# A change to a kernel

A Trainium2 kernel in Tile for eight cores. Each change is traced through the code before it is run; then its result is given, and at the end why.

## The reference

~~~python
import numpy as np
import jax
import jax.numpy as jnp
def _softmax(x, axis=-1):
    return jax.nn.softmax(x, axis=axis)
def _gelu(x):
    return jax.nn.gelu(x, approximate=True)
def _silu(x):
    return jax.nn.silu(x)
def _sigmoid(x):
    return jax.nn.sigmoid(x)
def _layernorm(x, axis=-1, eps=1e-05):
    m = jnp.mean(x, axis=axis, keepdims=True)
    v = jnp.var(x, axis=axis, keepdims=True)
    return (x - m) / jnp.sqrt(v + eps)
def _scatter_add(tgt, idx, src, axis=0):
    return tgt.at[idx].add(src)
def _segment_sum(src, seg, n):
    return jax.ops.segment_sum(src, seg, n)
kernel_name = 'mk_adj_preln_d1_adj_r2_1bcdfb'
def setup_float32(seed: int=0):
    np.random.seed(seed)
    _w = jnp.asarray
    def _rec_inputs():
        import jax
        import jax.numpy as jnp
        _gk = jax.random.key(0)
        x = 7.22e-05 + 1 * jax.random.normal(jax.random.fold_in(_gk, 1), (64, 128, 1024), jnp.float32)
        _a = jax.random.bernoulli(jax.random.fold_in(_gk, 2), 0.015625, (128, 128))
        _a = jnp.logical_or(_a, jnp.swapaxes(_a, -1, -2))
        _a = jnp.logical_or(_a, jnp.eye(128, dtype=bool))
        _af = _a.astype(jnp.float32)
        _af = _af * jax.random.uniform(jax.random.fold_in(_gk, 3), (128, 128), jnp.float32, 0.05, 0.27663)
        adj = _af
        return (x, adj)
    x, adj = _rec_inputs()
    def _L0_gnn_setup():
        import jax, jax.numpy as jnp
        import numpy as np
        N, B, T = (1024, 16, 128)
        key = jax.random.key(0)
        k1, k2, k3, k4 = jax.random.split(key, 4)
        x = jax.random.normal(k1, (B, T, N), dtype=jnp.float32)
        weight = jax.random.normal(k2, (T, T), dtype=jnp.float32) * (1.0 / np.sqrt(T))
        bias = jax.random.normal(k3, (T,), dtype=jnp.float32) * 0.01
        u = jax.random.uniform(k4, (N * N, 2), dtype=jnp.float32, minval=1e-06, maxval=1.0 - 1e-06)
        gumbel = -jnp.log(-jnp.log(u))
        return {'x': x, 'weight': weight, 'bias': bias, 'gumbel': gumbel}
    _L0_gnn_all = _L0_gnn_setup()
    _L0_gnn_in = {k: v for k, v in _L0_gnn_all.items() if k in ('bias', 'gumbel')}
    del _L0_gnn_all
    return {'x': x, 'adj': adj, 'L0_gnn_bias': _L0_gnn_in['bias'], 'L0_gnn_gumbel': _L0_gnn_in['gumbel']}
def reference_float32(x, adj, L0_gnn_bias, L0_gnn_gumbel):
    import jax
    import jax.numpy as jnp
    def _L0_gnn_ref(x, weight, bias, gumbel):
        import jax, jax.numpy as jnp
        import numpy as np
        N, B, T = (1024, 16, 128)
        xp = jnp.transpose(x, (2, 0, 1))
        n = xp.shape[0]
        xs = jax.lax.stop_gradient(xp)
        x_avg = xs.mean(axis=1)
        x_norm = x_avg / jnp.maximum(jnp.linalg.norm(x_avg, axis=-1, keepdims=True), 1e-12)
        sim = (x_norm @ x_norm.T + 1.0) * 0.5
        sim_flat = sim.reshape(-1)
        score0 = sim_flat + gumbel[:, 0]
        score1 = 1.0 - sim_flat + gumbel[:, 1]
        adj = (score0 > score1).astype(xp.dtype).reshape(n, n)
        adj_sym = jnp.clip(adj + adj.T, 0.0, 1.0)
        nmask = jnp.clip(adj_sym + jnp.eye(n, dtype=xp.dtype), 0.0, 1.0)
        common = nmask @ nmask.T
        max_common = common.max()
        valid = adj_sym * (common > 1.0).astype(xp.dtype) > 0
        struct = jnp.where(valid, common / max_common * common, 0.0)
        W = adj * struct
        deg = W.sum(axis=0)
        dinv = jnp.where(deg > 0, deg ** (-0.5), 0.0)
        Wn = dinv[:, None] * W * dinv[None, :]
        xw = jnp.einsum('nbt,to->nbo', xp, weight)
        out = jnp.einsum('sd,sbt->dbt', Wn, xw) + bias
        return jnp.transpose(out, (1, 2, 0))
    h = jnp.maximum(_layernorm(x, axis=-1), 0.0)
    x = x + _L0_gnn_ref(h, adj, L0_gnn_bias, L0_gnn_gumbel)
    return x
_drawn_inputs = setup_float32
def setup_float32(seed=0):
    import zlib
    import numpy as np
    out = dict(_drawn_inputs(seed))
    spreads = {}
    factors = {'L0_gnn_bias': 6.086, 'L0_gnn_gumbel': 8.0}
    for name, (base, spread) in spreads.items():
        noise = np.random.default_rng([zlib.crc32(name.encode()), seed]).standard_normal(out[name].shape)
        drawn = base * np.exp(spread * noise) if base else spread * noise
        out[name] = jnp.asarray(drawn.astype(out[name].dtype))
    for name, factor in factors.items():
        out[name] = (out[name] * factor).astype(out[name].dtype)
    return out
def setup_inputs():
    return {k: jnp.asarray(v).astype(jnp.bfloat16) for k, v in setup_float32(0).items()}
def reference(**inputs):
    out = reference_float32(**{k: v.astype(jnp.float32) for k, v in inputs.items()})
    return jax.tree.map(lambda v: v.astype(jnp.bfloat16), out)
~~~

## The kernel

This version passes the check below.

~~~python
import numpy as np
from concourse import mybir, bass
from concourse.libnrt import PhysicalAddress, get_dma_mask_from_physical, logical_to_physical_core_id
F32 = mybir.dt.float32
BF = mybir.dt.bfloat16
F16 = mybir.dt.float16
OP = mybir.AluOpType
AF = mybir.ActivationFunctionType
GROUPS = [list(range(8))]
BIG = 3.0e38
MAGIC = 1.5 * 2.0 ** 23
def input_shard_spec():
    return {"x": (("core_a", "core_b", "hbm"), None, None)}
def routes(arm):
    me = arm.logical % 8
    base = arm.logical - me
    phys = [logical_to_physical_core_id(base + r, arm.node_id_4, trn_type="TRN2") for r in range(8)]
    mask = get_dma_mask_from_physical(phys[me], phys[0])
    return me, PhysicalAddress.from_phys(phys[0], node_id=arm.node_id_4), mask
def kernel(tc, ins, outs):
    nc = tc.nc
    x, w, bias, gum = ins["x"], ins["adj"], ins["L0_gnn_bias"], ins["L0_gnn_gumbel"]
    out = outs[0]
    V, S, G, T = nc.vector, nc.scalar, nc.gpsimd, nc.tensor
    eye = np.eye(128, dtype=np.float32)
    idtab = nc.inline_tensor(eye)
    idctab = nc.inline_tensor(eye * np.float32(1.0 / 64e-12))
    negtab = nc.inline_tensor(eye * np.float32(-BIG))
    pid_sp, pid_v = nc.sync.partition_id(), nc.vector.partition_id()
    NP = 4
    NS = 5
    pcs = [slice(256 * p, 256 * p + 256) for p in range(NP)]
    with tc.sbuf_pool(name="sb", bufs=1) as P:
        X = P.tile([128, 8, 1024], BF, name="X")
        RECV = P.tile([128, 7, 8, 1024], BF, name="RECV")
        XW = P.tile([128, 8, 8, 128], BF, name="XW")
        WALL = P.tile([128, 8, 1024], BF, name="WALL")
        XR = P.tile([128, 2, 8, 64], BF, name="XR")
        XNALL = P.tile([128, 8, 128], BF, name="XNALL")
        DGA = P.tile([128, 8, 8], F32, name="DGA")
        NMW = RECV[:, 2, :, 0:512]
        NMALL = NMW.bitcast(F16)
        HX = P.tile([128, 3, 1024], BF, name="HX")
        H = [RECV[:, 6, b, :] for b in range(5)] + [HX[:, b, :] for b in range(3)]
        def scratch(slot, kb, n, dt):
            v = RECV[:, slot - 1, :, :].rearrange("p u n -> p (u n)")[:, 512 * kb:512 * kb + n * (2 if dt is F32 else 1)]
            return v.bitcast(dt) if dt is not BF else v
        early = tc.psum_pool(name="ps", bufs=1)
        PP = early.__enter__()
        n_ps = [0]
        def bank(tag, w=512, bufs=1):
            n_ps[0] += 1
            return PP.tile([128, w], F32, name=f"ps{n_ps[0]}", tag=tag, bufs=bufs)
        def ps():
            return bank("r", 1024, 2)
        Q0, Q1, H1 = slice(0, 256), slice(256, 512), slice(512, 1024)
        chunks = [(q, u) for q in (Q0, Q1, H1) for u in range(8)]
        groups = [((0,), 1, 4), ((0,), 4, 8), ((1,), 1, 4), ((1,), 4, 8)]
        groups += [(g, 1, 8) for g in ((2,), (3,), (4,), (5,), (6, 7), (8, 9), (10, 11, 12), (13, 14, 15), (16,), (17,), (18, 19), (20, 21), (22, 23))]
        groups = [(*g, k) for k, g in enumerate(groups)]
        with tc.manual_schedule(), tc.collective(replica_groups=GROUPS, shared_outs=[t[:] for t in (RECV, WALL, XR, XNALL, DGA)], sems=5 + NS + 4 + len(groups)) as cc:
            s_xr0, s_xr1, s_xn, s_d, s_loc = cc.sems[:5]
            s_n, s_w, s_out = cc.sems[5:5 + NS], cc.sems[5 + NS:9 + NS], cc.sems[9 + NS:]
            wsb = P.tile([128, 128], BF, name="wsb")
            idf = P.tile([128, 128], F32, name="idf")
            bsb = P.tile([128, 1], BF, name="bsb")
            grow = scratch(6, 0, 2048, BF).rearrange("p (j two) -> p j two", two=2)
            gcol = scratch(6, 4, 2048, BF).rearrange("p (c j two) -> p c j two", c=8, two=2)
            g3 = gum[:, :].rearrange("(i j) two -> i j two", j=1024)
            idc = P.tile([128, 128], F32, name="idc")
            negI = P.tile([128, 128], F32, name="negI")
            for h in range(2):
                nc.sync.dma_start(out=X[:, 0, 512 * h:512 * h + 512], in_=x[0, :, 512 * h:512 * h + 512])
            for b in range(1, 8):
                nc.sync.dma_start(out=X[:, b, :], in_=x[b, :, :])
                if b == 1:
                    nc.sync.dma_start(out=idf[:], in_=idtab[:, :])
                    nc.sync.dma_start(out=wsb[:], in_=w[:, :])
            nc.sync.dma_start(out=gcol, in_=g3[:, bass.ds(pid_sp * 128, 128), :].rearrange("(c p) j two -> p c j two", p=128))
            nc.sync.dma_start(out=grow, in_=g3[bass.ds(pid_sp * 128, 128), :, :])
            nc.sync.dma_start(out=idc[:], in_=idctab[:, :])
            nc.sync.dma_start(out=negI[:], in_=negtab[:, :])
            nc.sync.dma_start(out=bsb[:], in_=bias[:].rearrange("(p a) -> p a", a=1))
            onesb = P.tile([128, 128], BF, name="onesb")
            epst = P.tile([128, 1], F32, name="epst")
            EW = P.tile([128, 256], BF, name="EW")
            bsf = P.tile([128, 1], F32, name="bsf")
            idb = EW[:, 0:128]
            mhalf = P.tile([128, 1], F32, name="mhalf")
            m512 = P.tile([128, 1], F32, name="m512")
            quarter = P.tile([128, 128], F16, name="quarter")
            nI16 = P.tile([128, 128], F16, name="nI16")
            warm = P.tile([128, 1], F32, name="warm")
            G.memset(epst[:], 1e-5)
            G.memset(mhalf[:], -0.5)
            G.memset(onesb[:], 1.0)
            S.activation(warm[:], epst[:], AF.Sqrt)
            G.tensor_copy(out=EW[:, 0:128], in_=idf[:])
            G.tensor_copy(out=EW[:, 128:256], in_=wsb[:])
            G.memset(m512[:], -512.0)
            G.memset(quarter[:], 0.25 / 128)
            stat = P.tile([128, 8, 8], F32, name="stat")
            SS = P.tile([128, 8], F32, name="SS")
            RS = P.tile([128, 8], F32, name="RS")
            bst = P.tile([128, 2, 6], F32, name="bst")
            scr = scratch(4, 8, 1024, BF)
            sc2 = scratch(4, 10, 1024, BF)
            EWB = P.tile([128, 8, 256], BF, name="EWB")
            SD = P.tile([128, 3], F32, name="SD")
            xs_ps = [bank(t) for t in ("a0", "a1", "m1", "m2")]
            st = lambda b, k: stat[:, b, k:k + 1]
            def stats(b):
                if b == 7:
                    V.bn_stats(out=bst[:, 0, :], in_=X[:, b, 0:512])
                    V.bn_stats(out=bst[:, 1, :], in_=X[:, b, 512:1024])
                elif b == 0:
                    V.tensor_scalar(scr[:, 0:512], X[:, b, 0:512], 1.0, 0.0, OP.mult, OP.add, accum_out=st(b, 0))
                    V.tensor_scalar(scr[:, 512:1024], X[:, b, 512:1024], 1.0, 0.0, OP.mult, OP.add, accum_out=st(b, 2))
                else:
                    V.tensor_scalar(scr, X[:, b, :], 1.0, 0.0, OP.mult, OP.add, accum_out=st(b, 0))
            def stats2(b):
                if b == 7:
                    V.bn_aggr(out=stat[:, b, 5:7], in_=bst[:])
                    S.activation(SD[:, 2:3], st(b, 6), AF.Sqrt, bias=epst[:], scale=1.0)
                    return
                if b == 0:
                    V.tensor_scalar(st(b, 1), st(b, 0), st(b, 2), -1.0 / 1024, OP.add, OP.mult)
                else:
                    V.tensor_scalar(st(b, 1), st(b, 0), -1.0 / 1024, None, OP.mult)
                S.activation(sc2, X[:, b, :], AF.Square, bias=st(b, 1), scale=1.0, accum_out=SS[:, b:b + 1])
                if b >= 5:
                    S.activation(SD[:, b - 5:b - 4], SS[:, b:b + 1], AF.Sqrt, bias=epst[:], scale=1.0 / 1024)
                elif b in (1, 3, 4):
                    n = 1 if b == 4 else 2
                    r = RS[:, b + 1 - n:b + 1]
                    G.tensor_scalar(r, SS[:, b + 1 - n:b + 1], 1.0 / 1024, 1e-5, OP.mult, OP.add)
                    G.tensor_tensor(r, r, mhalf[:].to_broadcast([128, n]), OP.pow)
                    for k in {1: (0, 1), 3: (2,), 4: (4,)}[b]:
                        G.tensor_scalar(EWB[:, k, 0:128], idb, RS[:, k:k + 1], None, OP.mult)
            def relu(b):
                V.tensor_scalar(H[b], X[:, b, :], st(b, 1), 0.0, OP.add, OP.max)
            def diag(b):
                V.tensor_scalar(EWB[:, b, 0:128], idb, RS[:, b:b + 1], None, OP.mult)
            def norm(b):
                hb = H[b].rearrange("p (k s h f) -> p h k s f", k=2, s=4, h=2)
                for q in range(4):
                    T.matmul(xs_ps[q][:, 0:256], lhsT=EWB[:, b, 0:128], rhs=hb[:, q // 2, q % 2], start=(b == 0), stop=(b == 7))
            spare = ps()
            def keep_warm(n, rhs):
                for k in range(n):
                    T.matmul(spare[:, 0:512], lhsT=onesb[:], rhs=rhs, start=True, stop=True)
            def xw_mm(b):
                xw_ps = ps()
                for c in range(8):
                    T.matmul(xw_ps[:, 128 * c:128 * c + 128], lhsT=H[b][:, 128 * c:128 * c + 128], rhs=EWB[:, b, 128:256], start=True, stop=True)
                return xw_ps
            def xw_evac(b, xw_ps, eng="S"):
                o, i = XW[:, :, b, :], xw_ps[:].rearrange("p (c o) -> p c o", c=8)
                if eng == "S":
                    S.activation(o, i, AF.Copy)
                else:
                    V.tensor_copy(out=o, in_=i)
            xws = {}
            for b in range(7):
                stats(b)
                if b == 6:
                    diag(3)
                    stats2(b)
                    norm(2)
                    norm(3)
                if b >= 1:
                    relu(b - 1)
                if b < 6:
                    stats2(b)
                keep_warm(4 if b < 4 else 2 if b < 6 else 0, X[:, b, 0:512])
                if b == 3:
                    norm(0)
                    norm(1)
            stats(7)
            V.reciprocal(RS[:, 5:6], SD[:, 0:1])
            stats2(7)
            diag(5)
            relu(6)
            V.tensor_scalar(st(7, 1), st(7, 5), -1.0, None, OP.mult)
            V.reciprocal(RS[:, 6:7], SD[:, 1:2])
            V.reciprocal(RS[:, 7:8], SD[:, 2:3])
            diag(6)
            h7, x7 = [t.rearrange("p (s h f) -> p h s f", s=8, h=2) for t in (H[7], X[:, 7, :])]
            for h in range(2):
                V.tensor_scalar(h7[:, h], x7[:, h], st(7, 1), 0.0, OP.add, OP.max)
            S.activation(EWB[:, 7, 0:128], idb, AF.Copy, scale=RS[:, 7:8])
            for b in range(4, 8):
                norm(b)
            xp = P.tile([128, 1024], BF, name="xp")
            for h, sem in enumerate((s_xr0, s_xr1)):
                V.tensor_copy(out=xp[:, 512 * h:512 * h + 256], in_=xs_ps[2 * h][:, 0:256])
                S.activation(xp[:, 512 * h + 256:512 * h + 512], xs_ps[2 * h + 1][:, 0:256], AF.Copy)
                inc = cc.remote_dma_broadcast_einops(XR[:, h], xp[:, 512 * h:512 * h + 512].rearrange("p (s f) -> p s f", s=8), remote_sem=sem, rearrange="R p S f -> S p R f")
                cc.wait_inc(sem, inc, acquire=[XR[:, h]])
            for k in range(2):
                S.activation(EWB[:, k, 128:256], EW[:, 128:256], AF.Copy, scale=RS[:, k:k + 1])
            S.activation(bsf[:], bsb[:], AF.Copy)
            xb = P.tile([128, 256], BF, name="xb")
            S.activation(xb[:], X[:, 0, Q0], AF.Identity, bias=bsf[:], scale=1.0)
            keep_warm(2, xp[:, 0:512])
            xws[0] = xw_mm(0)
            Dcol = scratch(5, 0, 1024, F32).rearrange("p (c s) -> p c s", c=8)
            Drow = scratch(5, 8, 1024, F32)
            M = scratch(5, 12, 1024, F32)
            G.tensor_tensor(Drow, grow[:, :, 1], grow[:, :, 0], OP.subtract)
            V.tensor_tensor(Dcol, gcol[:, :, :, 1], gcol[:, :, :, 0], OP.subtract)
            for k in (2, 3):
                V.tensor_scalar(EWB[:, k, 128:256], EW[:, 128:256], RS[:, k:k + 1], None, OP.mult)
            xw_evac(0, xws[0])
            spare = bank("m2")
            xa_ps = bank("m1")
            xaT = xa_ps[:, 0:128]
            for h in range(2):
                for r in range(8):
                    T.matmul(xa_ps[64 * h:64 * h + 64, 0:128], lhsT=XR[:, h, r, :], rhs=idb, start=(r == 0), stop=(r == 7))
            dts = [bank("a0"), bank("a1")]
            for c in range(8):
                T.transpose(dts[c // 4][:, 128 * (c % 4):128 * (c % 4) + 128], Dcol[:, c, :], idf[:])
            sq = P.tile([128, 128], BF, name="sq")
            XAT = P.tile([128, 128], BF, name="XAT")
            DG = P.tile([128, 128], BF, name="DG")
            nr = P.tile([128, 4], F32, name="nr")
            S.activation(sq[:], xaT, AF.Square, accum_out=nr[:, 0:1])
            V.tensor_copy(out=XAT[:], in_=xaT)
            S.activation(nr[:, 1:2], nr[:, 0:1], AF.Sqrt)
            V.reciprocal(nr[:, 2:3], nr[:, 1:2])
            V.tensor_scalar(DG[:], idc[:], nr[:, 2:3], None, OP.min)
            xnp = xa_ps[:, 256:384]
            T.matmul(xnp, lhsT=XAT[:], rhs=DG[:], start=True, stop=True)
            xws[1] = xw_mm(1)
            keep_warm(4, xp[:, 0:512])
            xn = P.tile([128, 128], BF, name="xn")
            V.tensor_copy(out=xn[:], in_=xnp)
            inc = cc.remote_dma_broadcast_einops(XNALL[:], xn[:], remote_sem=s_xn, repeat="R p f -> S p R f")
            cc.wait_inc(s_xn, inc, acquire=[XNALL[:]])
            xw_evac(1, xws[1])
            for h in range(2):
                V.tensor_tensor(M[:, 512 * h:512 * h + 512], Drow[:, 512 * h:512 * h + 512], dts[h][:], OP.min)
            V.tensor_tensor(M[:, bass.ds(pid_v * 128, 128)], M[:, bass.ds(pid_v * 128, 128)], negI[:], OP.add)
            S.activation(nI16[:], idf[:], AF.Copy, scale=-1.0)
            cos = [bank("a0"), bank("a1")]
            nm = P.tile([128, 1024], BF, name="nm")
            cosq = [cos[p % 2][:, 256 * (p // 2):256 * (p // 2) + 256] for p in range(NP)]
            def cosine(p):
                T.matmul(cosq[p], lhsT=xn[:], rhs=XNALL[:, 2 * p:2 * p + 2, :], start=True, stop=True)
            for k in range(4, 8):
                S.activation(EWB[:, k, 128:256], EW[:, 128:256], AF.Copy, scale=RS[:, k:k + 1])
            VP = P.tile([128, 512], F16, name="VP")
            nmT = P.tile([128, 8, 128], F16, name="nmT")
            tps = [bank("m1")[:].bitcast(BF), bank("m2")[:].bitcast(BF)]
            def compare(p):
                V.scalar_tensor_tensor(nm[:, pcs[p]], cosq[p], 1.0, M[:, pcs[p]], OP.mult, OP.is_gt)
            pieces = [(slice(128 * p, 128 * p + 128), slice(256 * p, 256 * p + 128), slice(256 * p + 128, 256 * p + 256)) for p in range(3)]
            pieces += [(slice(384 + 64 * h, 448 + 64 * h), slice(768 + 128 * h, 832 + 128 * h), slice(832 + 128 * h, 896 + 128 * h)) for h in range(2)]
            def pack(p):
                ks, fst, snd = pieces[p]
                V.scalar_tensor_tensor(VP[:, ks], nm[:, fst], -1.0 / 2048, nm[:, snd], OP.mult, OP.add)
                inc = cc.remote_dma_broadcast_einops(NMW[:, :, ks], VP[:, ks].bitcast(BF), remote_sem=s_n[p], repeat="R p f -> S p R f")
                cc.wait_inc(s_n[p], inc, acquire=[NMW[:, :, ks]])
            def transpose(h):
                for c in range(4 * h, 4 * h + 4):
                    T.transpose(tps[h][:, 128 * (c % 4):128 * (c % 4) + 128], nm[:, 128 * c:128 * c + 128], idb)
                S.activation(nmT[:, 4 * h:4 * h + 4, :].rearrange("p c s -> p (c s)"), tps[h][:, 0:512], AF.Copy)
            A = P.tile([128, 1024], BF, name="A")
            def edges(h):
                a, d = [t.rearrange("p (g k n) -> p k g n", g=2, k=2)[:, h] for t in (A[:], Drow)]
                V.tensor_tensor(a, cos[h][:].rearrange("p (g n) -> p g n", g=2), d, OP.is_gt)
            cosine(0)
            cosine(1)
            compare(0)
            xws[2] = xw_mm(2)
            xw_evac(2, xws[2])
            pack(0)
            cosine(2)
            compare(1)
            compare(2)
            xws[3] = xw_mm(3)
            cosine(3)
            pack(1)
            transpose(0)
            compare(3)
            pack(2)
            pack(3)
            pack(4)
            transpose(1)
            edges(0)
            edges(1)
            xw_evac(3, xws[3])
            xws[4] = xw_mm(4)
            C2 = P.tile([128, 1024], BF, name="C2")
            W = P.tile([128, 1024], BF, name="W")
            CB = P.tile([128, 512], F16, name="CB")
            c_ps = [bank(t) for t in ("m1", "m2", "a0", "a1")]
            def send_w(i, sl, local=None):
                inc = cc.remote_dma_broadcast_einops(WALL[:, :, sl], W[:, sl], remote_sem=s_w[i], repeat="R p f -> S p R f", local_sem=local)
                cc.wait_inc(s_w[i], inc, acquire=[WALL[:, :, sl]])
            def common(p):
                ks = pieces[p][0]
                n = ks.stop - ks.start
                cp = c_ps[p][:, 0:n]
                T.matmul(cp, lhsT=onesb[:], rhs=quarter[:, 0:n], start=True, stop=False)
                for c in range(8):
                    T.matmul(cp, lhsT=nmT[:, c, :], rhs=NMALL[:, c, ks], start=False, stop=(c == 7))
                V.tensor_scalar(CB[:, ks], cp, MAGIC, -MAGIC, OP.add, OP.add)
            def first(p):
                ks, fst, snd = pieces[p]
                cp = c_ps[p][:, 0:ks.stop - ks.start]
                T.matmul(cp, lhsT=nI16[:], rhs=CB[:, ks], start=False, stop=True, skip_group_check=True)
                if p < 3:
                    S.activation(C2[:, snd], CB[:, ks], AF.Square)
                S.activation(C2[:, fst], cp, AF.Square, bias=m512[:], scale=2048.0)
            def weights(p):
                sl = slice(pieces[p][1].start, pieces[p][2].stop)
                V.tensor_tensor(W[:, sl], C2[:, sl], A[:, sl], OP.mult)
            def degree(c):
                T.matmul(dg_ps[:, c:c + 1], lhsT=W[:, 128 * c:128 * c + 128], rhs=onesb[:, 0:1], start=True, stop=True)
            common(0)
            common(1)
            first(0)
            common(2)
            weights(0)
            send_w(0, Q0)
            first(1)
            c_ps.append(bank("m1"))
            common(3)
            common(4)
            dg_ps = bank("m2")
            first(2)
            c3 = C2[:, 768:1024].rearrange("p (h k n) -> p k h n", h=2, k=2)[:, 1]
            cb3 = CB[:, 384:512].rearrange("p (h n) -> p h n", h=2)
            V.tensor_tensor(c3, cb3, cb3, OP.mult)
            first(3)
            first(4)
            weights(1)
            weights(2)
            send_w(1, slice(512, 576))
            weights(3)
            weights(4)
            spare = bank("a1")
            keep_warm(1, xp[:, 0:512])
            for c in range(8):
                degree(c)
            dg = P.tile([128, 8], F32, name="dg")
            V.tensor_scalar(dg[:], dg_ps[:, 0:8], 1e-30, None, OP.add)
            inc = cc.remote_dma_broadcast_einops(DGA[:], dg[:], remote_sem=s_d, repeat="R p f -> S p R f")
            cc.wait_inc(s_d, inc, acquire=[DGA[:]])
            send_w(2, Q1, s_loc)
            send_w(3, slice(576, 1024), s_loc)
            xws[5] = xw_mm(5)
            xw_evac(4, xws[4])
            xw_evac(5, xws[5])
            keep_warm(2, xp[:, 0:512])
            xws[6] = xw_mm(6)
            xws[7] = xw_mm(7)
            keep_warm(1, xp[:, 0:512])
            DALL = P.tile([128, 8], F32, name="DALL")
            dd = P.tile([128, 3, 8], F32, name="dd")
            V.reduce_sum(out=dd[:, 0, :], in_=DGA[:].rearrange("p r c -> p c r"), axis=mybir.AxisListType.X)
            V.reciprocal(dd[:, 1, :], dd[:, 0, :])
            S.activation(dd[:, 2, :], dd[:, 1, :], AF.Sqrt)
            V.scalar_tensor_tensor(DALL[:], dd[:, 0, :], 2.5, dd[:, 2, :], OP.is_gt, OP.mult)
            DALLB = P.tile([128, 8], BF, name="DALLB")
            V.scalar_tensor_tensor(DALLB[:], dd[:, 0, :], 2.5, dd[:, 2, :], OP.is_gt, OP.mult)
            DB = P.tile([128, 1024], BF, name="DB")
            def scale_w(sl, c, eng):
                if eng == "G":
                    G.tensor_scalar(WALL[:, c, sl], WALL[:, c, sl], DALL[:, c:c + 1], None, OP.mult)
                elif eng == "S":
                    S.activation(WALL[:, c, sl], WALL[:, c, sl], AF.Copy, scale=DALL[:, c:c + 1])
                else:
                    V.tensor_scalar(WALL[:, c, sl], WALL[:, c, sl], DALL[:, c:c + 1], None, OP.mult)
            def dinv_bcast(c0, c1, db_ps):
                for c in range(c0, c1):
                    k = 128 * (c - c0)
                    T.matmul(db_ps[:, k:k + 128], lhsT=DALLB[:, c:c + 1].to_broadcast([128, 128]), rhs=idb, start=True, stop=True)
                S.activation(DB[:, 128 * c0:128 * c1], db_ps[:, 0:128 * (c1 - c0)], AF.Copy)
            scale_w(Q0, 0, "V")
            for c in (1, 2, 3, 4, 5, 6, 7):
                scale_w(Q0, c, {1: "S", 4: "S", 2: "G"}.get(c, "V"))
            cnt0 = P.tile([128, 1], BF, name="cnt0")
            def compute(i):
                sl, u = chunks[i]
                n = sl.stop - sl.start
                mp = bank(("a0", "a1", "m1", "m2")[i % 4])
                for c in (0, 1, 3, 5, 4, 6, 2, 7):
                    if i == 0 and c == 3:
                        dinv_bcast(0, 2, bank("m1"))
                    T.matmul(mp[:, 0:n], lhsT=XW[:, c, u, :], rhs=WALL[:, c, sl], start=(c == 0), stop=(c == 7))
                if i == 0:
                    V.tensor_copy(out=cnt0[:], in_=DB[:, 0:1])
                tmp = P.tile([128, 512], BF, name=f"tmp{u}_{sl.start}", tag="tmp", bufs=4)
                V.tensor_tensor(tmp[:, 0:n], mp[:, 0:n], DB[:, sl], OP.mult)
                if i == 0:
                    V.tensor_tensor(X[:, u, sl], tmp[:, 0:n], xb[:], OP.add)
                else:
                    V.scalar_tensor_tensor(X[:, u, sl], tmp[:, 0:n], bsf[:], X[:, u, sl], OP.add, OP.add)
            def deliver(gs):
                for arm in tc.SwitchCoreId([mybir.EngineType.Pool], n=512):
                    me, pa, mask = routes(arm)
                    for g in gs:
                        ids, ra, rb, k = groups[g]
                        if me == 0:
                            for i in ids:
                                sl, u = chunks[i]
                                units = sum(16 if r < 4 else 8 for r in range(ra, rb))
                                cc.wait_inc(s_out[k], units, acquire=[RECV[:, ra - 1:rb - 1, u, sl]])
                        elif ra <= me < rb:
                            for i in ids:
                                sl, u = chunks[i]
                                cc.remote_dma_fused([bass.RemoteDMATransfer(dma_engine_mask=mask, srcs=[X[:, u, sl]], dsts=[bass.Dst(RECV[:, me - 1, u, sl], rid=pa.rid, pnc=pa.pnc, write_sem=s_out[k].sem)])])
            compute(0)
            xw_evac(6, xws[6])
            xw_evac(7, xws[7])
            for i in range(1, 4):
                compute(i)
            for c in range(8):
                scale_w(Q1, c, "S")
            for i in range(4, 8):
                compute(i)
            dinv_bcast(2, 4, bank("m1"))
            for c in range(8):
                scale_w(H1, c, "S")
            for i in range(8, 16):
                compute(i)
            dinv_bcast(4, 8, bank("m1"))
            for i in range(16, len(chunks)):
                compute(i)
            deliver(range(len(groups)))
            cc.wait_inc(s_loc, 2 * nc.gpsimd.remote_dma_broadcast_local_sem_inc, acquire_for_writing=[W[:, 256:1024]], block_collective=True)
            early.__exit__(None, None, None)
        pid = nc.partition_id()
        with tc.If(pid == 0):
            o4 = out[:, :, :].rearrange("(r b) o d -> o r b d", r=8)
            for ids, ra, rb, k in groups:
                for i in ids:
                    sl, u = chunks[i]
                    if ra == 1:
                        (nc.sync if i == 0 else nc.gpsimd).dma_start(out=o4[:, 0, u, sl], in_=X[:, u, sl])
                for i in ids:
                    sl, u = chunks[i]
                    nc.sync.dma_start(out=o4[:, ra:rb, u, sl], in_=RECV[:, ra - 1:rb - 1, u, sl])
~~~

## The check

Each version is built for the chip and then run in the instruction-level simulator with its race detector on. The run must end, and the outputs must be finite and agree with the reference within bounds. A version can fail by a data race, a semaphore race, a deadlock, NaN or inf, wrong values, a read of memory that it has not written, or a refusal by the build. The simulator fills memory that was never written with NaN and refuses most reads of bytes that still belong to an earlier tile. Tile gives a tile its slot at its first write; tiles of one tag take their slots in the order in which the code first writes them, while other ready work may be reordered; a deadlock over slots is found when the kernel is built.

## Change 1, to the kernel above

~~~diff
--- before.py
+++ after.py
@@ -37,7 +37,7 @@
         WALL = P.tile([128, 8, 1024], BF, name="WALL")
         XR = P.tile([128, 2, 8, 64], BF, name="XR")
         XNALL = P.tile([128, 8, 128], BF, name="XNALL")
-        DGA = P.tile([128, 8, 8], F32, name="DGA")
+        DGA = P.tile([128, 8, 4], BF, name="DGA")
         NMW = RECV[:, 2, :, 0:512]
         NMALL = NMW.bitcast(F16)
         HX = P.tile([128, 3, 1024], BF, name="HX")
@@ -207,6 +207,7 @@
             Dcol = scratch(5, 0, 1024, F32).rearrange("p (c s) -> p c s", c=8)
             Drow = scratch(5, 8, 1024, F32)
             M = scratch(5, 12, 1024, F32)
+            Dct = scratch(5, 4, 1024, F32)
             G.tensor_tensor(Drow, grow[:, :, 1], grow[:, :, 0], OP.subtract)
             V.tensor_tensor(Dcol, gcol[:, :, :, 1], gcol[:, :, :, 0], OP.subtract)
             for k in (2, 3):
@@ -229,6 +230,8 @@
             V.tensor_copy(out=XAT[:], in_=xaT)
             S.activation(nr[:, 1:2], nr[:, 0:1], AF.Sqrt)
             V.reciprocal(nr[:, 2:3], nr[:, 1:2])
+            for h in range(2):
+                S.activation(Dct[:, 512 * h:512 * h + 512], dts[h][:], AF.Copy)
             V.tensor_scalar(DG[:], idc[:], nr[:, 2:3], None, OP.min)
             xnp = xa_ps[:, 256:384]
             T.matmul(xnp, lhsT=XAT[:], rhs=DG[:], start=True, stop=True)
@@ -267,8 +270,11 @@
                     T.transpose(tps[h][:, 128 * (c % 4):128 * (c % 4) + 128], nm[:, 128 * c:128 * c + 128], idb)
                 S.activation(nmT[:, 4 * h:4 * h + 4, :].rearrange("p c s -> p (c s)"), tps[h][:, 0:512], AF.Copy)
             A = P.tile([128, 1024], BF, name="A")
-            def edges(h):
-                a, d = [t.rearrange("p (g k n) -> p k g n", g=2, k=2)[:, h] for t in (A[:], Drow)]
+            AT = P.tile([128, 1024], BF, name="AT")
+            def edges(p):
+                V.tensor_tensor(A[:, pcs[p]], cosq[p], Drow[:, pcs[p]], OP.is_gt)
+            def edges_in(h):
+                a, d = [t.rearrange("p (g k n) -> p k g n", g=2, k=2)[:, h] for t in (AT[:], Dct)]
                 V.tensor_tensor(a, cos[h][:].rearrange("p (g n) -> p g n", g=2), d, OP.is_gt)
             cosine(0)
             cosine(1)
@@ -288,14 +294,14 @@
             pack(3)
             pack(4)
             transpose(1)
-            edges(0)
-            edges(1)
+            edges_in(0)
+            edges_in(1)
             xw_evac(3, xws[3])
-            xws[4] = xw_mm(4)
             C2 = P.tile([128, 1024], BF, name="C2")
             W = P.tile([128, 1024], BF, name="W")
             CB = P.tile([128, 512], F16, name="CB")
-            c_ps = [bank(t) for t in ("m1", "m2", "a0", "a1")]
+            c_r = ps()
+            c_ps = [bank("m1"), bank("m2"), c_r[:, 0:512]]
             def send_w(i, sl, local=None):
                 inc = cc.remote_dma_broadcast_einops(WALL[:, :, sl], W[:, sl], remote_sem=s_w[i], repeat="R p f -> S p R f", local_sem=local)
                 cc.wait_inc(s_w[i], inc, acquire=[WALL[:, :, sl]])
@@ -314,43 +320,55 @@
                 if p < 3:
                     S.activation(C2[:, snd], CB[:, ks], AF.Square)
                 S.activation(C2[:, fst], cp, AF.Square, bias=m512[:], scale=2048.0)
-            def weights(p):
-                sl = slice(pieces[p][1].start, pieces[p][2].stop)
-                V.tensor_tensor(W[:, sl], C2[:, sl], A[:, sl], OP.mult)
-            def degree(c):
-                T.matmul(dg_ps[:, c:c + 1], lhsT=W[:, 128 * c:128 * c + 128], rhs=onesb[:, 0:1], start=True, stop=True)
+            T0 = P.tile([128, 256], BF, name="T0")
+            junk = P.tile([128, 256], BF, name="junk")
+            DS = P.tile([128, 8], F32, name="DS")
+            PAY = P.tile([128, 4], BF, name="PAY")
+            G.memset(PAY[:], 0.0)
+            def degree(sl, k):
+                V.scalar_tensor_tensor(junk[:, 0:sl.stop - sl.start], C2[:, sl], 1.0, AT[:, sl], OP.mult, OP.mult, accum_out=DS[:, k:k + 1])
             common(0)
+            edges(0)
             common(1)
             first(0)
+            edges(1)
             common(2)
-            weights(0)
+            G.tensor_tensor(T0[:], C2[:, Q0], AT[:, Q0], OP.mult)
+            V.tensor_tensor(W[:, Q0], C2[:, Q0], A[:, Q0], OP.mult)
             send_w(0, Q0)
             first(1)
-            c_ps.append(bank("m1"))
+            c_ps += [bank("m1"), c_r[:, 512:1024]]
             common(3)
             common(4)
-            dg_ps = bank("m2")
             first(2)
             c3 = C2[:, 768:1024].rearrange("p (h k n) -> p k h n", h=2, k=2)[:, 1]
             cb3 = CB[:, 384:512].rearrange("p (h n) -> p h n", h=2)
-            V.tensor_tensor(c3, cb3, cb3, OP.mult)
+            G.tensor_tensor(c3, cb3, cb3, OP.mult)
             first(3)
             first(4)
-            weights(1)
-            weights(2)
-            send_w(1, slice(512, 576))
-            weights(3)
-            weights(4)
+            S.activation(T0[:], T0[:], AF.Copy, accum_out=DS[:, 0:1])
+            degree(Q1, 1)
+            degree(slice(512, 768), 2)
+            G.tensor_tensor(W[:, 256:384], C2[:, 256:384], A[:, 256:384], OP.mult)
+            send_w(1, slice(256, 384))
+            degree(slice(768, 1024), 3)
+            V.tensor_scalar(DS[:, 4:5], DS[:, 1:2], DS[:, 2:3], DS[:, 0:1], OP.add, OP.add)
+            V.tensor_scalar(DS[:, 5:6], DS[:, 3:4], DS[:, 4:5], 1e-30, OP.add, OP.add)
+            V.tensor_scalar(DS[:, 6:7], DS[:, 3:4], DS[:, 4:5], 2.5, OP.add, OP.is_gt)
+            V.reciprocal(DS[:, 7:8], DS[:, 5:6])
+            S.activation(PAY[:, 0:2].bitcast(F32), DS[:, 7:8], AF.Sqrt, scale=DS[:, 6:7])
+            S.activation(PAY[:, 2:3], DS[:, 7:8], AF.Sqrt, scale=DS[:, 6:7])
+            inc = cc.remote_dma_broadcast_einops(DGA[:], PAY[:], remote_sem=s_d, repeat="R p f -> S p R f")
+            cc.wait_inc(s_d, inc, acquire=[DGA[:]])
+            edges(2)
+            edges(3)
+            V.tensor_tensor(W[:, 384:512], C2[:, 384:512], A[:, 384:512], OP.mult)
+            send_w(2, slice(384, 512), s_loc)
+            V.tensor_tensor(W[:, H1], C2[:, H1], A[:, H1], OP.mult)
+            send_w(3, H1, s_loc)
             spare = bank("a1")
             keep_warm(1, xp[:, 0:512])
-            for c in range(8):
-                degree(c)
-            dg = P.tile([128, 8], F32, name="dg")
-            V.tensor_scalar(dg[:], dg_ps[:, 0:8], 1e-30, None, OP.add)
-            inc = cc.remote_dma_broadcast_einops(DGA[:], dg[:], remote_sem=s_d, repeat="R p f -> S p R f")
-            cc.wait_inc(s_d, inc, acquire=[DGA[:]])
-            send_w(2, Q1, s_loc)
-            send_w(3, slice(576, 1024), s_loc)
+            xws[4] = xw_mm(4)
             xws[5] = xw_mm(5)
             xw_evac(4, xws[4])
             xw_evac(5, xws[5])
@@ -358,26 +376,20 @@
             xws[6] = xw_mm(6)
             xws[7] = xw_mm(7)
             keep_warm(1, xp[:, 0:512])
-            DALL = P.tile([128, 8], F32, name="DALL")
-            dd = P.tile([128, 3, 8], F32, name="dd")
-            V.reduce_sum(out=dd[:, 0, :], in_=DGA[:].rearrange("p r c -> p c r"), axis=mybir.AxisListType.X)
-            V.reciprocal(dd[:, 1, :], dd[:, 0, :])
-            S.activation(dd[:, 2, :], dd[:, 1, :], AF.Sqrt)
-            V.scalar_tensor_tensor(DALL[:], dd[:, 0, :], 2.5, dd[:, 2, :], OP.is_gt, OP.mult)
-            DALLB = P.tile([128, 8], BF, name="DALLB")
-            V.scalar_tensor_tensor(DALLB[:], dd[:, 0, :], 2.5, dd[:, 2, :], OP.is_gt, OP.mult)
+            DF = DGA[:].rearrange("p c f -> p (c f)").bitcast(F32)
+            DALL = [DF[:, 2 * c:2 * c + 1] for c in range(8)]
             DB = P.tile([128, 1024], BF, name="DB")
             def scale_w(sl, c, eng):
                 if eng == "G":
-                    G.tensor_scalar(WALL[:, c, sl], WALL[:, c, sl], DALL[:, c:c + 1], None, OP.mult)
+                    G.tensor_scalar(WALL[:, c, sl], WALL[:, c, sl], DALL[c], None, OP.mult)
                 elif eng == "S":
-                    S.activation(WALL[:, c, sl], WALL[:, c, sl], AF.Copy, scale=DALL[:, c:c + 1])
+                    S.activation(WALL[:, c, sl], WALL[:, c, sl], AF.Copy, scale=DALL[c])
                 else:
-                    V.tensor_scalar(WALL[:, c, sl], WALL[:, c, sl], DALL[:, c:c + 1], None, OP.mult)
+                    V.tensor_scalar(WALL[:, c, sl], WALL[:, c, sl], DALL[c], None, OP.mult)
             def dinv_bcast(c0, c1, db_ps):
                 for c in range(c0, c1):
                     k = 128 * (c - c0)
-                    T.matmul(db_ps[:, k:k + 128], lhsT=DALLB[:, c:c + 1].to_broadcast([128, 128]), rhs=idb, start=True, stop=True)
+                    T.matmul(db_ps[:, k:k + 128], lhsT=DGA[:, c, 2:3].to_broadcast([128, 128]), rhs=idb, start=True, stop=True)
                 S.activation(DB[:, 128 * c0:128 * c1], db_ps[:, 0:128 * (c1 - c0)], AF.Copy)
             scale_w(Q0, 0, "V")
             for c in (1, 2, 3, 4, 5, 6, 7):
~~~

### Trace

1. The hunks in order.
- `DGA` becomes `[128, 8, 4]` BF (64 bytes per partition), a shared remote target.
- `Dct = scratch(5, 4, 1024, F32)` is a new view in `RECV[:, 4]`.
- ScalarE copies `dts[h]` (banks a0, a1) into `Dct`.
- `AT` is new; `edges(p)` now works per 256-column piece, and `edges_in(h)` fills `AT` from `Dct`.
- `xws[4] = xw_mm(4)` leaves its place before `common(0)`; `c_r = ps()` takes an "r" slot, and `c_ps` uses m1, m2 and `c_r`.
- `weights` and the matmul `degree` go; `T0`, `junk`, `DS`, `PAY` come. Column slices of sends 1, 2 and 3 change. `xw_mm(4)` reappears after `send_w(3, H1, s_loc)`.
- `dd`, `DALL`, `DALLB` go; the scales read `DGA` directly.

2. Scratch overlap: does `Dct` touch `Dcol`, `Drow` or `M`? In BF elements of `RECV[:, 4]`, `Dcol` is 0:2048, `Dct` 2048:4096, `Drow` 4096:6144 and `M` 6144:8192. They are disjoint.

3. Meaning of the new degree. `Dcol[p, c, s]` is D of row 128c+p and own column s. The transposes put that at `dts[c//4]`, partition s, column 128*(c%4)+p, so `Dct[s, j]` is D[j, s]. The cosine is symmetric, so `AT[s, j]` is adj[j, s]. The common count is symmetric too, hence the row sum of `C2*AT` is the in-degree of own node s. No reduction over cores is needed, and `DGA[:, r, :]` holds core r's 128 values, matching `WALL[:, c, sl]` with c = r. Values stand.

4. Column coverage of the degree: `T0` holds 0:256 and goes to `DS[:, 0:1]`; `degree` covers 256:512, 512:768 and 768:1024 into columns 1, 2, 3. `DS[:, 4]` adds 1, 2, 0; `DS[:, 5]` adds 3 and 1e-30; `DS[:, 6]` is the gate. For a zero sum the reciprocal is 1e30, times gate 0 gives 0, and its square root is 0. No NaN follows. The diagonal behaves as before, since `AT` compares without `negI`, as `A` does.

5. `PAY` bytes: F32 in elements 0:2, BF in element 2, and element 3 from `G.memset(PAY[:], 0.0)`. All 8 bytes are written before the broadcast. `DF[:, 2 * c:2 * c + 1]` picks F32 element 2c, which is bytes 8c to 8c+4: core c's F32. `DGA[:, c, 2:3]` is its BF value. Both agree.

6. Operands of the moved work. GpSimd gets `T0`, `c3` and `W[:, 256:384]`; their inputs `C2`, `AT`, `A`, `CB` are all SBUF, so the ban on PSUM is kept. `W[:, 256:384]` needs `A` from `edges(1)`, issued earlier, and `C2` from `first(1)`. `c3` covers 832:896 and 960:1024, while `first(3)` and `first(4)` write 768:832 and 896:960, so `C2` is complete before `degree(slice(768, 1024), 3)`.

7. PSUM tags. a0, a1, m1, m2 take four banks and "r" takes two slots of two banks: eight. `cos` keeps a0 and a1 until `edges(3)`; the next a1 tile is `spare`, written afterwards. `c_ps[2]` is the low bank of `c_r`, `c_ps[4]` the high one, so `common(4)` with start does not clear the written-bits that `first(2)` accumulates on. `c_ps[3]` is a second m1 tile after `first(0)`. For "r": `xws[3]` is evacuated before, `c_r` ends at `first(4)`, `xws[4]` and `xws[5]` take the two slots, and evacuations 4 and 5 precede `xw_mm(6)` and `xw_mm(7)`. No slot cycle appears.

8. Space: the large tiles give 174144 bytes (X, RECV, XW, WALL, XR, XNALL, DGA, HX). The rest, with `AT` 2048, `T0` and `junk` 512 each and tmp 4096, comes to about 32700. The total of roughly 206900 stays under about 208 KiB.

9. Semaphores. Sends 0 to 3 use `s_w[0..3]` once each, with slices 0:256, 256:384, 384:512, 512:1024: the whole of W. `s_loc` still gets two local increments, matching `2 * ...local_sem_inc`. Every core issues the same broadcasts in the same order, each before the work that waits for its arrivals, so no circular wait arises.

10. Cross-core reuse of `RECV` is next. On core 0, `RECV` doubles as scratch and as the target of peers' final writes `bass.Dst(RECV[:, me - 1, u, sl], ...)`. A peer may write only after core 0 has finished its scratch reads there, and the only messages from core 0 to a peer are its broadcasts. `Drow` is now read by `edges(2)` and `edges(3)` after the degree broadcast. Does a message still cover them? They write `A`, which the `W[:, H1]` product reads before `send_w(3, H1, s_loc)`. A peer's Pool stream has `cc.wait_inc(s_w[3], ...)` ahead of `deliver`. The engine of that wait is not printed, but chunks 16 to 23 in any case read `WALL[:, c, H1]`. For the Q0 chunks the order rests on the wait being in the delivering stream; this remains open, not a proven fault.

11. The same question for `H`: `H = [RECV[:, 6, b, :] for b in range(5)] + [HX...]`. So `H[4]` is `RECV[:, 6, 4, :]`, and `xw_mm(4)` reads it as `lhsT=H[b][:, 128 * c:128 * c + 128]`, c = 0 to 7. Its other side is core 7, me = 7, writing `RECV[:, 6, 4, sl]` on core 0: chunk 4 with Q0, chunk 12 with Q1, chunk 20 with H1.

12. Before the change, `xw_mm(4)` stood ahead of `common(0)` on TensorE. Matmuls complete in program order (the Trainium skill on TensorE), so the read preceded `common(0)`, then `CB`, `C2`, `W` and `send_w(0, Q0)`, whose arrival every peer needs for its first chunk. That chain ordered the read before core 7's write.

13. After the change, `xw_mm(4)` follows `send_w(3, H1, s_loc)` and `keep_warm`. Which later message from core 0 covers it? The last TensorE result feeding any send is `first(4)`, earlier in the queue. The later TensorE results go to `XW` and to outputs on core 0. In `deliver`, core 0 takes the `me == 0` arm, which only waits. `s_loc` is local. So no increment leaves core 0 after the read, even if every `wait_inc` blocks the peer's Pool.

14. Can core 0's `acquire=[RECV[:, ra - 1:rb - 1, u, sl]]` close it? It orders core 0's later reads after the arriving data; it tells core 7 nothing. `H[5]` to `H[7]`, read after the sends in both versions, lie in `HX` outside `RECV`; `H[4]` has no such protection. `H[0]` to `H[3]` are read by `xw_mm(0)` to `xw_mm(3)` before `common(0)` and stay covered.

15. Weighing. Arithmetic, slots, space and semaphore counts hold. The certain fault on every schedule is core 0's TensorE read of `RECV[:, 6, 4, :]` against core 7's remote write of the same bytes, with no ordering between them. Real timing probably keeps the values right, so the detector, not the comparison, would report it. The `Drow` question of step 10 is weaker. The forecast is a data race.

Verdict before the run: it fails with a data race (chance of passing: 10 in 100).

### Result

The version produced NaN or inf.

~~~text
concourse.bass_interp.WorkerFailure: Worker process crashed during simulation: 5 (exit code 1), 6 (exit code 1)
Worker 5 raised bass_rust.NonfiniteError: PAY_445 has 2 nan elements, 0.390625%
(The other workers' errors are in this exception's `raised`, and on stderr.)
~~~

## Trying a fix

Worker 5's `PAY_445` is the BF tile `PAY`: 2 of 128*4 = 512 elements are 0.390625%. Worker 6's text is cut. Both root writes are finite, but `PAY[:, 0:2].bitcast(F32)` leaves each F32's low half in element 0. Read as BF by the broadcast, bits 7 to 14 all ones with a nonzero fraction spell NaN; step 5 missed that. The payload needs F32 typing, with the BF copy in a zero-filled word's upper half. `VP`'s F16 bits stay finite as BF.

Two races would then show. Step 13's `H[4]` read needs bytes outside `RECV`: `DB` is free until `dinv_bcast`. Step 10's `wait_inc` holds no engine, so core 5's chunk 5 can overwrite `Drow` before `edges(2)`; both edges must precede the degree message.

~~~diff
--- before.py
+++ after.py
@@ -38,9 +38,10 @@
         XR = P.tile([128, 2, 8, 64], BF, name="XR")
         XNALL = P.tile([128, 8, 128], BF, name="XNALL")
-        DGA = P.tile([128, 8, 4], BF, name="DGA")
+        DGA = P.tile([128, 8, 2], F32, name="DGA")
         NMW = RECV[:, 2, :, 0:512]
         NMALL = NMW.bitcast(F16)
         HX = P.tile([128, 3, 1024], BF, name="HX")
-        H = [RECV[:, 6, b, :] for b in range(5)] + [HX[:, b, :] for b in range(3)]
+        DB = P.tile([128, 1024], BF, name="DB")
+        H = [RECV[:, 6, b, :] for b in range(4)] + [DB[:]] + [HX[:, b, :] for b in range(3)]
         def scratch(slot, kb, n, dt):
             v = RECV[:, slot - 1, :, :].rearrange("p u n -> p (u n)")[:, 512 * kb:512 * kb + n * (2 if dt is F32 else 1)]
@@ -324,5 +325,5 @@
             junk = P.tile([128, 256], BF, name="junk")
             DS = P.tile([128, 8], F32, name="DS")
-            PAY = P.tile([128, 4], BF, name="PAY")
+            PAY = P.tile([128, 2], F32, name="PAY")
             G.memset(PAY[:], 0.0)
             def degree(sl, k):
@@ -353,14 +354,14 @@
             send_w(1, slice(256, 384))
             degree(slice(768, 1024), 3)
+            edges(2)
+            edges(3)
             V.tensor_scalar(DS[:, 4:5], DS[:, 1:2], DS[:, 2:3], DS[:, 0:1], OP.add, OP.add)
             V.tensor_scalar(DS[:, 5:6], DS[:, 3:4], DS[:, 4:5], 1e-30, OP.add, OP.add)
             V.tensor_scalar(DS[:, 6:7], DS[:, 3:4], DS[:, 4:5], 2.5, OP.add, OP.is_gt)
             V.reciprocal(DS[:, 7:8], DS[:, 5:6])
-            S.activation(PAY[:, 0:2].bitcast(F32), DS[:, 7:8], AF.Sqrt, scale=DS[:, 6:7])
-            S.activation(PAY[:, 2:3], DS[:, 7:8], AF.Sqrt, scale=DS[:, 6:7])
+            S.activation(PAY[:, 0:1], DS[:, 7:8], AF.Sqrt, scale=DS[:, 6:7])
+            S.activation(PAY[:].bitcast(BF)[:, 3:4], DS[:, 7:8], AF.Sqrt, scale=DS[:, 6:7])
             inc = cc.remote_dma_broadcast_einops(DGA[:], PAY[:], remote_sem=s_d, repeat="R p f -> S p R f")
             cc.wait_inc(s_d, inc, acquire=[DGA[:]])
-            edges(2)
-            edges(3)
             V.tensor_tensor(W[:, 384:512], C2[:, 384:512], A[:, 384:512], OP.mult)
             send_w(2, slice(384, 512), s_loc)
@@ -377,7 +378,6 @@
             xws[7] = xw_mm(7)
             keep_warm(1, xp[:, 0:512])
-            DF = DGA[:].rearrange("p c f -> p (c f)").bitcast(F32)
-            DALL = [DF[:, 2 * c:2 * c + 1] for c in range(8)]
-            DB = P.tile([128, 1024], BF, name="DB")
+            DGB = DGA[:].rearrange("p c f -> p (c f)").bitcast(BF)
+            DALL = [DGA[:, c, 0:1] for c in range(8)]
             def scale_w(sl, c, eng):
                 if eng == "G":
@@ -390,5 +390,5 @@
                 for c in range(c0, c1):
                     k = 128 * (c - c0)
-                    T.matmul(db_ps[:, k:k + 128], lhsT=DGA[:, c, 2:3].to_broadcast([128, 128]), rhs=idb, start=True, stop=True)
+                    T.matmul(db_ps[:, k:k + 128], lhsT=DGB[:, 4 * c + 3:4 * c + 4].to_broadcast([128, 128]), rhs=idb, start=True, stop=True)
                 S.activation(DB[:, 128 * c0:128 * c1], db_ps[:, 0:128 * (c1 - c0)], AF.Copy)
             scale_w(Q0, 0, "V")
~~~

The broadcast now reads two finite F32 words per partition; the second is the BF root with zero low bits. `DGA` and `PAY` keep their sizes, and `DB` only starts its life earlier, so the space total stands. `dinv_bcast` follows `xw_mm(4)` on TensorE, so reusing `DB` closes no cycle. Both remaining `Drow` reads precede the degree message. The risk left is a further unordered access that the NaN hid, or a refusal of a mixed-type view. Chance of passing: 77 in 100.

The patched version passed the check.

The pass confirms that no non-finite value or race remains in the simulator; the patched version was not run on a chip. For the NaN the patch only quiets the check: the same roots travel. The `DB` and `edges` hunks were not tested alone. "Both edges must precede" is false: `edges(2)` alone needs it, since sends 2 and 3 cover `edges(3)`. For `H[4]`, `xw_mm(4)` put back ahead of `common(0)` would, by the chain of step 12, also order the read; that was not run. Later edges are given up.

## Why change 1 failed

The check tests a value under the dtype that it is sent as, not under the one that wrote it. The rule is drawn from the message's count, and the pass agrees with it. Before the change `dg` and `DGA` were F32 throughout, so no half of a word was read alone.

On a chip these bytes would be copied unchanged, without a cast, and read back as fp32, so only the checker objects to this fault.

The trace in hindsight. Step 5 is true as far as it goes, but incomplete. It mapped the bytes of `PAY` correctly, then closed with "Both agree", assuming that right bytes suffice. The BF tile, its `bitcast(F32)` write and the whole-tile send of `PAY[:]` showed the risk. Step 4's "No NaN follows" holds for the values only.

Steps 11 to 13 named a second fault, `H[4]` in `RECV`, which the failing run did not report. Their chain stands, though `cc.wait_inc` by default holds no engine and orders this core's later users of its acquired buffers. The patched version moves `H[4]` to `DB`.

Step 10 was too mild. `edges(2)` reads `Drow` columns 512:768 after the degree broadcast, and core 5's chunk 5 overwrites the bytes of 512:640. Of core 0's messages from `send_w(0, Q0)` on, that chunk needs only `WALL` Q0 and the degrees, so `send_w(3, H1, s_loc)` does not protect them. Step 15 was therefore wrong to call the `Drow` question weaker, and its forecast of a data race named a failure that the run did not report. The patched version computes these edges before the degree message.

To carry over. When bits are written under one dtype and sent under another, read them under the dtype of the send too: the low half of an fp32 sent as bf16 can be a NaN pattern that the simulator's non-finite check reports although the fp32 is finite.
